# A change to a kernel

A Trainium2 kernel in Tile for eight cores. Each change is traced through the code before it is run; then its result is given, and at the end why.

## The inputs

From the reference program:

~~~python
kernel_name = 'mk_flamingo_gated_d1_seqx_r2_b7317b'
~~~

The reference program's inputs, by name, type and shape, before any split over the cores:

~~~text
x: bfloat16 [16, 224, 512]
ctx_1024: bfloat16 [16, 750, 512]
ctxb_2048x32: bfloat16 [16, 750, 32]
g_xattn: bfloat16 [1]
g_ffn: bfloat16 [1]
L0_xattn_Wq: bfloat16 [512, 512]
L0_xattn_bq: bfloat16 [512]
L0_xattn_Wk: bfloat16 [512, 512]
L0_xattn_bk: bfloat16 [512]
L0_xattn_Wv: bfloat16 [512, 512]
L0_xattn_bv: bfloat16 [512]
L0_xattn_Wo: bfloat16 [512, 512]
L0_xattn_bo: bfloat16 [512]
L0_ffn_router_w: bfloat16 [512, 16]
L0_ffn_wg_r: bfloat16 [16, 512, 128]
L0_ffn_wu_r: bfloat16 [16, 512, 128]
L0_ffn_wd_r: bfloat16 [16, 128, 512]
L0_ffn_wg_s: bfloat16 [2, 512, 256]
L0_ffn_wu_s: bfloat16 [2, 512, 256]
L0_ffn_wd_s: bfloat16 [2, 256, 512]
~~~

## The kernel

This version passes the check below. Parts that the changes do not touch are left out, as marked.

~~~python
import concourse.bass as bass
import concourse.tile as tile
from concourse import mybir
from concourse.masks import make_identity
F32 = mybir.dt.float32
F16 = mybir.dt.float16
BF16 = mybir.dt.bfloat16
I32 = mybir.dt.int32
U32 = mybir.dt.uint32
ALU = mybir.AluOpType
ACT = mybir.ActivationFunctionType
AX = mybir.AxisListType
SCALE = 1.0 / 32.0 ** 0.5
SAFE = 64.0
SAFE2 = (SAFE / SCALE) ** 2
NE = 16
KP = 125
def input_shard_spec():
    b = ("core_a", "core_b", "hbm")
    return {
        "x": (b, None, None),
        "ctx_1024": (b, None, None),
        "ctxb_2048x32": (b, None, None),
    }
def rstd_newton(nc, pool, var, rstd, shape, tag):
    v = pool.tile(shape, F32, name="nv" + tag)
    yi = pool.tile(shape, I32, name="nyi" + tag)
    a = pool.tile(shape, F32, name="na" + tag)
    y = pool.tile(shape, F32, name="ny" + tag)
    nc.vector.tensor_scalar(v[:], var, 1e-5, None, op0=ALU.add)
    nc.vector.tensor_scalar(yi[:], v[:].bitcast(I32), 1, None, op0=ALU.logical_shift_right)
    nc.vector.tensor_scalar(y[:].bitcast(I32), yi[:], -1.0, float(0x5F3759DF), op0=ALU.mult, op1=ALU.add)
    cur = y[:]
    for it in range(2):
        nc.vector.scalar_tensor_tensor(a[:], in0=cur, scalar=-0.5, in1=cur, op0=ALU.mult, op1=ALU.mult)
        nc.vector.tensor_tensor(a[:], a[:], v[:], op=ALU.mult)
        dst = rstd if it == 1 else y[:]
        nc.vector.scalar_tensor_tensor(dst, in0=a[:], scalar=1.5, in1=cur, op0=ALU.add, op1=ALU.mult)
PB = 10
WARM = 9
TS = 64
TSH = 6
NV = 6
NT = NE + NV
NS = NT * TS
NC = NS // 128
NG = (NT + 3) // 4
def kernel(tc, ins, outs):
    nc = tc.nc
    out = outs[0]
    x, ctx, en = ins["x"], ins["ctx_1024"], ins["ctxb_2048x32"]
    from contextlib import ExitStack
    es = ExitStack()
    with es:
        cp = es.enter_context(tc.sbuf_pool(name="const", bufs=1))
        wk = es.enter_context(tc.sbuf_pool(name="work", bufs=2))
        es2 = ExitStack()
        ap_ = es2.enter_context(tc.sbuf_pool(name="attn", bufs=1))
        dp = es.enter_context(tc.tile_pool(name="dram", bufs=1, space=bass.MemoryType.DRAM))
        pp = es.enter_context(tc.psum_pool(name="psA", bufs=1))
        x_sb = ap_.tile([112, 4, 512], BF16, name="x_sb")
        en_sb = ap_.tile([KP, 12, 32], BF16, name="en_sb")
        bt = cp.tile([12, 128], BF16, name="bt")
        bo_bc = ap_.tile([112, 512], BF16, name="bo_bc")
        g_sb = cp.tile([128, 2], BF16, name="g_sb")
        wq = ap_.tile([128, 4, 512], BF16, name="wq")
        wkk = ap_.tile([128, 4, 512], BF16, name="wkk")
        wv = ap_.tile([128, 4, 512], BF16, name="wv")
        wo = cp.tile([128, 4, 512], BF16, name="wo")
        rw = cp.tile([128, 4, 16], BF16, name="rw")
        wgs = cp.tile([128, 2, 4, 256], BF16, name="wgs")
        wus = cp.tile([128, 2, 4, 256], BF16, name="wus")
        wds = cp.tile([128, 4, 512], BF16, name="wds")
        wgr = cp.tile([128, 16, 4, 128], BF16, name="wgr")
        wur = cp.tile([128, 16, 4, 128], BF16, name="wur")
        wdr = cp.tile([128, 16, 512], BF16, name="wdr")
        def ctx_tile(b):
            return ap_.tile([KP, 6, 512], BF16, name="ctx_sb", tag="ctx")
        def load_ctx(b, t):
            for h in range(2):
                nc.sync.dma_start(out=t[:, 3 * h : 3 * h + 3, :], in_=ctx[b].rearrange("(p k) d -> p k d", k=6)[:, 3 * h : 3 * h + 3, :])
        def load_x(b):
            nc.sync.dma_start(out=x_sb[:, 2 * b : 2 * b + 2, :], in_=x[b].rearrange("(i p) d -> p i d", p=112))
        ctx_sb = [ctx_tile(0), None]
        def load_en(b):
            nc.sync.dma_start(out=en_sb[:, b * 6 : b * 6 + 6, :], in_=en[b].rearrange("(p k) d -> p k d", k=6))
        for i, nm in enumerate(["g_xattn", "g_ffn"]):
            nc.scalar.dma_start(out=g_sb[:, i : i + 1], in_=ins[nm][:].partition_broadcast(128))
        load_en(0)
        load_x(0)
        load_ctx(0, ctx_sb[0])
        nc.sync.dma_start(out=wkk[:], in_=ins["L0_xattn_Wk"].rearrange("(p k) n -> p k n", k=4))
        nc.sync.dma_start(out=wq[:], in_=ins["L0_xattn_Wq"].rearrange("(p k) n -> p k n", k=4))
        for i, nm in enumerate(["bq", "bk", "bv"]):
            nc.scalar.dma_start(out=bt[4 * i : 4 * i + 4, :], in_=ins["L0_xattn_" + nm].rearrange("(o p) -> o p", p=128))
        nc.sync.dma_start(out=wv[:], in_=ins["L0_xattn_Wv"].rearrange("(p k) n -> p k n", k=4))
        load_en(1)
        nc.sync.dma_start(out=bo_bc[:], in_=ins["L0_xattn_bo"][:].partition_broadcast(112))
        nc.sync.dma_start(out=wo[:], in_=ins["L0_xattn_Wo"].rearrange("(k p) n -> p k n", p=128))
        def load_late():
            nc.sync.dma_start(out=rw[:], in_=ins["L0_ffn_router_w"].rearrange("(p k) n -> p k n", k=4))
            for n in range(2):
                nc.sync.dma_start(out=wgs[:, n], in_=ins["L0_ffn_wg_s"][n].rearrange("(p k) m -> p k m", k=4))
                nc.sync.dma_start(out=wus[:, n], in_=ins["L0_ffn_wu_s"][n].rearrange("(p k) m -> p k m", k=4))
            nc.sync.dma_start(out=wds[:], in_=ins["L0_ffn_wd_s"].rearrange("n (c p) d -> p (n c) d", p=128))
            for q in range(4):
                s = slice(4 * q, 4 * q + 4)
                nc.sync.dma_start(out=wgr[:, s], in_=ins["L0_ffn_wg_r"][s].rearrange("e (p k) m -> p e k m", k=4))
                nc.sync.dma_start(out=wur[:, s], in_=ins["L0_ffn_wu_r"][s].rearrange("e (p k) m -> p e k m", k=4))
                nc.sync.dma_start(out=wdr[:, s], in_=ins["L0_ffn_wd_r"][s].rearrange("e p d -> p e d"))
            for b in range(1):
                nc.sync.dma_start(out=xs_d[b][:, :].rearrange("(p j) d -> p j d", p=128), in_=zt[:].unsqueeze(1).to_broadcast([128, NS // 128, 512]))
        wz = cp.tile([128, 128], BF16, name="wz")
        nc.vector.memset(wz[:], 0.0)
        idf = cp.tile([128, 128], F32, name="idf")
        make_identity(nc, idf[:])
        idb = cp.tile([128, 128], BF16, name="idb")
        idh = cp.tile([128, 128], F16, name="idh")
        ones_b = cp.tile([128, 32], BF16, name="ones_b")
        nc.vector.memset(ones_b[:], 1.0)
        ones_f = cp.tile([2, 128], F32, name="ones_f")
        nc.vector.memset(ones_f[:], 1.0)
        hm = cp.tile([128, 4], BF16, name="hm")
        nc.vector.memset(hm[:], 0.0)
        for j in range(4):
            nc.vector.memset(hm[32 * j : 32 * j + 32, j : j + 1], 1.0)
        hmf = cp.tile([128, 4], F32, name="hmf")
        nc.vector.tensor_copy(hmf[:], hm[:])
        io_ri = cp.tile([112, 112], I32, name="io_ri")
        nc.gpsimd.iota(io_ri[:], pattern=[[1, 112]], base=0, channel_multiplier=0)
        io_ci = cp.tile([112, 1], I32, name="io_ci")
        nc.gpsimd.iota(io_ci[:], pattern=[[0, 1]], base=0, channel_multiplier=1)
        io_r = cp.tile([112, 112], F32, name="io_r")
        io_c = cp.tile([112, 1], F32, name="io_c")
        tri = cp.tile([112, 112], BF16, name="tri")
        onesm = cp.tile([112, 112], BF16, name="onesm")
        u64 = cp.tile([16, 16], BF16, name="u64")
        u1 = cp.tile([16, 16], BF16, name="u1")
        def route_consts():
            nc.vector.tensor_copy(io_r[:], io_ri[:])
            nc.vector.tensor_copy(io_c[:], io_ci[:])
            nc.vector.memset(onesm[:], 1.0)
            nc.vector.tensor_scalar(tri[:], io_r[:], io_c[:], None, op0=ALU.is_gt)
            nc.vector.tensor_scalar(u64[:], io_r[0:16, 0:16], io_c[0:16], float(TS), op0=ALU.is_gt, op1=ALU.mult)
            nc.vector.tensor_scalar(u1[:], io_r[0:16, 0:16], io_c[0:16], None, op0=ALU.is_ge)
        tg = cp.tile([128, 2], F32, name="tg")
        xnT = ap_.tile([128, 4, 448], F16, name="xnT")
        qT = ap_.tile([128, 4, 448], F16, name="qT")
        kT = ap_.tile([128, 4, 2, 6, 128], F16, name="kT")
        v_sb = ap_.tile([KP, 12, 512], BF16, name="v_sb")
        oT = cp.tile([128, 4, 448], F16, name="oT")
        gate_bc = ap_.tile([128, 2, 750], F16, name="gate_bc")
        bs = ap_.tile([112, 512], F32, name="bs")
        xb = cp.tile([112, 4, 512], F32, name="xb")
        x2 = xb
        xn2T = cp.tile([128, 4, 448], F16, name="xn2T")
        bcol = cp.tile([128, 12], F32, name="bcol")
        flag_i = cp.tile([1, 1], I32, name="flag_i")
        xs_d = [dp.tile([NS, 512], F16, name=f"xs_d{b}") for b in range(1)]
        y_d = [dp.tile([NS, 512], BF16, name=f"y_d{b}") for b in range(1)]
        posu = [cp.tile([112, 4], U32, name=f"posu{b}") for b in range(1)]
        expi = [cp.tile([1, NV], I32, name=f"expi{b}") for b in range(1)]
        w2s = cp.tile([112, 2, 2], F32, name="w2s")
        combT_d = dp.tile([16, 224], F16, name="combT_d")
        comb1 = [None]
        zt = ap_.tile([128, 512], F16, name="zt")
        nc.gpsimd.memset(zt[:], 0.0)
        mx = cp.tile([128, 12], F32, name="mx")
        nc.vector.memset(mx[:], 0.0)
        for d in range(4):
            nc.gpsimd.memset(kT[:, d, :, :, KP:128], 0.0)
        def mmt(shape, dt, name):
            return pp.tile(shape, dt, name=name, tag="mm", bufs=2)
        def sct():
            return pp.tile([128, 2, 512], F32, name="sc", tag="sc", bufs=3)
        def scv(shape, dt, name):
            return pp.tile(shape, dt, name=name, tag="sc", bufs=3)
        gh = wk.tile([KP, 12], F32, name="gh", bufs=1)
        def gate1(b):
            bb = slice(b * 6, b * 6 + 6)
            es_ = wk.tile([KP, 6], F32, name="es_")
            em = wk.tile([KP, 1], F32, name="em")
            nc.vector.tensor_reduce(es_[:], en_sb[:, bb, :], axis=AX.X, op=ALU.add, apply_absolute_value=True)
            nc.vector.tensor_reduce(em[:], es_[:], axis=AX.X, op=ALU.max)
            return es_, em
        def gate1t(em):
            emt = mmt([1, KP], F32, "emt")
            nc.tensor.transpose(emt[:], em[:], idf[0:KP, 0:KP])
            return emt
        def gate2(b, es_, emt):
            em1 = wk.tile([1, 1], F32, name="em1")
            nc.vector.tensor_reduce(em1[:], emt[:], axis=AX.X, op=ALU.max)
            nc.vector.tensor_scalar(em1[:], em1[:], 32e-8, None, op0=ALU.add)
            nc.vector.reciprocal(em1[:], em1[:])
            emb = mmt([KP, 1], F32, "emb")
            nc.tensor.matmul(emb[:], lhsT=ones_f[0:1, 0:KP], rhs=em1[:], start=True, stop=True)
            gt = wk.tile([KP, 6], F32, name="gt")
            nc.vector.tensor_scalar(gt[:], es_[:], emb[:], 0.1, op0=ALU.mult, op1=ALU.is_gt)
            nc.vector.tensor_scalar(gh[:, b * 6 : b * 6 + 6], gt[:], 0.9, 0.1, op0=ALU.mult, op1=ALU.add)
            gw = ap_.tile([KP, 6, 128], F16, name="gw", tag="gw")
            nc.gpsimd.tensor_copy(gw[:], gh[:, b * 6 : b * 6 + 6].unsqueeze(2).to_broadcast([KP, 6, 128]))
            return gw
        def gate3(b, gw):
            for c in range(2):
                gp = mmt([128, 3, KP], F32, "gp")
                for j in range(3):
                    nc.tensor.matmul(gp[:, j, :], lhsT=gw[:, c * 3 + j, :], rhs=idh[0:KP, 0:KP], start=True, stop=True)
                nc.scalar.activation(gate_bc[:, b, c * 375 : c * 375 + 375], gp[:].rearrange("p a c -> p (a c)"), ACT.Copy)
        def ln1a(b):
            mv = wk.tile([112, 2, 2], F32, name="mv", bufs=1)
            for i in range(2):
                st = wk.tile([112, 6], F32, name="st")
                nc.vector.bn_stats(st[:], x_sb[:, 2 * b + i, :])
                nc.vector.bn_aggr(mv[:, i, :], st[:])
            return mv
        def ln1b(b, mv):
            rs = wk.tile([112, 2, 1], F32, name="rs", bufs=1)
            rstd_newton(nc, wk, mv[:, :, 1:2], rs[:], [112, 2, 1], "1")
            xns = []
            for i in range(2):
                xn = wk.tile([112, 512], F16, name="xn")
                nc.vector.tensor_scalar(xn[:], x_sb[:, 2 * b + i, :], mv[:, i, 0:1], rs[:, i, :], op0=ALU.subtract, op1=ALU.mult)
                xns.append(xn)
            return xns
        def ln1_t(b, xns):
            for i in range(2):
                t = 2 * b + i
                tp = mmt([128, 4, 112], F16, "tp")
                for k in range(4):
                    nc.tensor.transpose(tp[:, k, :], xns[i][:].rearrange("p (a k) -> p k a", k=4)[:, k, :], idh[0:112, 0:112])
                nc.scalar.activation(xnT[:, :, t * 112 : t * 112 + 112], tp[:], ACT.Copy)
        def qproj(b):
            for d2 in range(2):
                qp = mmt([128, 2, 224], F32, "qp")
                for j in range(2):
                    for k in range(4):
                        d = d2 * 2 + j
                        nc.tensor.matmul(qp[:, j, :], lhsT=wq[:, k, d * 128 : d * 128 + 128], rhs=xnT[:, k, b * 224 : b * 224 + 224], start=(k == 0), stop=(k == 3))
                for j in range(2):
                    d = d2 * 2 + j
                    nc.vector.tensor_scalar(qT[:, d, b * 224 : b * 224 + 224], qp[:, j, :], bcol[:, d : d + 1], None, op0=ALU.add)
        ctxT = {}
        def ctx_transpose(b, kts):
            if b not in ctxT:
                ctxT[b] = ap_.tile([128, 4, 750], BF16, name="ctxT", tag="ctxT")
            for kt in kts:
                tp = mmt([128, 4, 128], BF16, "tpc")
                for k in range(4):
                    nc.tensor.transpose(tp[:, k, 0:KP], ctx_sb[b][:, kt, :].rearrange("p (a k) -> p k a", k=4)[:, k, :], idb[0:KP, 0:KP])
                dst = ctxT[b][:, :, kt * KP : kt * KP + KP]
                if b == 0 and kt not in (3, 4):
                    nc.scalar.activation(dst, tp[:, :, 0:KP], ACT.Copy)
                else:
                    nc.vector.tensor_copy(dst, tp[:, :, 0:KP])
# ... lines 255 to 267 left out
        def vproj(b, kts):
            for kt in kts:
                vp = mmt([KP, 512], F32, "vp")
                for k in range(4):
                    nc.tensor.matmul(vp[:], lhsT=ctxT[b][:, k, kt * KP : kt * KP + KP], rhs=wv[:, k, :], start=(k == 0), stop=(k == 3))
                if kt == kts[-1]:
                    nc.scalar.activation(v_sb[:, b * 6 + kt, :], vp[:], ACT.Copy)
                else:
                    nc.vector.tensor_copy(v_sb[:, b * 6 + kt, :], vp[:])
        pt = {}
        def scores(b, d, half):
            units = [(0, 0), (0, 1), (1, 0)] if half == 0 else [(1, 1), (2, 0), (2, 1)]
            scs = [sct() for _ in units]
            def mm(u, kk, hh):
                kp_, hp = units[u]
                h, kt = hp * 2 + hh, kp_ * 2 + kk
                nc.tensor.matmul(
                    scs[u][:, hh, kk * 224 : kk * 224 + 224],
                    lhsT=kT[32 * h : 32 * h + 32, d, b, kt, :], rhs=qT[32 * h : 32 * h + 32, d, b * 224 : b * 224 + 224],
                    start=True, stop=True,
                )
# ... lines 289 to 295 left out
            for u, (kp_, hp) in enumerate(units):
                p = ap_.tile([128, 2, 448], BF16, name="p", tag="p", bufs=PB)
# ... lines 298 to 302 left out
            ps = ap_.tile([128, 2, 448], BF16, name="ps", tag="ps", bufs=4)
            nc.gpsimd.tensor_tensor(ps[:], pt[(b, d, 0, hp)][:], pt[(b, d, 1, hp)][:], op=ALU.add)
            pt[(b, d, hp)] = ps
        def pv(b, d):
            acc = mmt([128, 2, 224], F32, "acc")
            def val(kts, hs):
                for kt in kts:
                    for h in hs:
                        p = pt[(b, d, kt // 2, h // 2)]
                        nc.tensor.matmul(
                            acc[32 * h : 32 * h + 32, 0, :], lhsT=v_sb[:, b * 6 + kt, d * 128 + h * 32 : d * 128 + h * 32 + 32],
                            rhs=p[0:KP, h % 2, (kt % 2) * 224 : (kt % 2) * 224 + 224],
                            start=(kt == 0), stop=(kt == 5), skip_group_check=True, tile_position=(0, 32 * h),
                        )
            def den(src, hs, last):
                for kk in range(2):
                    for h in hs:
                        p = pt[(b, d, h // 2)] if src == 3 else pt[(b, d, src, h // 2)]
                        nc.tensor.matmul(
                            acc[32 * h : 32 * h + 32, 1, :], lhsT=ones_b[0:KP, :], rhs=p[0:KP, h % 2, kk * 224 : kk * 224 + 224],
                            start=False, stop=(last and kk == 1), skip_group_check=True, tile_position=(0, 32 * h),
                        )
# ... lines 325 to 336 left out
            r = wk.tile([128, 224], F32, name="r")
# ... lines 338 to 340 left out
        def norms_sq(b):
            qs = ap_.tile([128, 4, 224], BF16, name="qsq")
            nc.gpsimd.tensor_tensor(qs[:], qT[:, :, b * 224 : b * 224 + 224], qT[:, :, b * 224 : b * 224 + 224], op=ALU.mult)
            return qs
        ksqs = {}
        def ksq_(b, d):
            ks = ap_.tile([128, 6, 128], BF16, name="ksq", bufs=3)
            nc.gpsimd.tensor_tensor(ks[:], kT[:, d, b], kT[:, d, b], op=ALU.mult)
            ksqs[(b, d)] = ks
        def norms(b, ds, qs=None):
            nk = mmt([128, 20, 4], F32, "nk")
            for i, d in enumerate(ds):
                for j in range(6):
                    nc.tensor.matmul(nk[:, i * 6 + j, :], lhsT=ksqs[(b, d)][:, j, :], rhs=hm[:], start=True, stop=True)
            if qs is not None:
                for d in range(4):
                    for i in range(2):
                        nc.tensor.matmul(nk[0:112, 12 + d * 2 + i, :], lhsT=qs[:, d, i * 112 : i * 112 + 112], rhs=hm[:], start=True, stop=True)
                nc.vector.tensor_reduce(mx[0:112, b : b + 1], nk[0:112, 12:20, :].rearrange("p a b -> p (a b)"), axis=AX.X, op=ALU.max)
            nc.vector.tensor_reduce(mx[:, 4 + 2 * b + ds[0] // 2 : 5 + 2 * b + ds[0] // 2], nk[:, 0:12, :].rearrange("p a b -> p (a b)"), axis=AX.X, op=ALU.max)
        def bound():
            m1 = wk.tile([128, 2], F32, name="m1", bufs=1)
# ... lines 363 to 367 left out
            m2 = wk.tile([1, 2], F32, name="m2", bufs=1)
            nc.vector.tensor_reduce(m2[:], mxt[:], axis=AX.X, op=ALU.max)
            m3 = wk.tile([1, 1], F32, name="m3", bufs=1)
# ... lines 371 to 373 left out
        bvw = ap_.tile([128, 4, 112], BF16, name="bvw")
        def bias_pre():
            for d in range(4):
                nc.gpsimd.tensor_copy(bvw[:, d, :], bcol[:, 8 + d : 9 + d].to_broadcast([128, 112]))
        def bias_out():
            bp = mmt([112, 512], F32, "bp")
            for d in range(4):
                nc.tensor.matmul(bp[:], lhsT=bvw[:, d, :], rhs=wo[:, d, :], start=(d == 0), stop=(d == 3))
            nc.vector.tensor_tensor(bs[:], bp[:], bo_bc[:], op=ALU.add)
            nc.vector.tensor_scalar(bs[:], bs[:], tg[0:112, 0:1], None, op0=ALU.mult)
        def set_xb(ts):
            for t in ts:
                nc.gpsimd.tensor_tensor(xb[:, t, :], x_sb[:, t, :], bs[:], op=ALU.add)
        def oproj(b, mv2, psf):
            for i in range(2):
                t = b * 2 + i
                op2 = psf([112, 512], F32, "op2")
                for d in range(4):
                    nc.tensor.matmul(op2[:], lhsT=oT[:, d, t * 112 : t * 112 + 112], rhs=wo[:, d, :], start=(d == 0), stop=(d == 3))
                nc.vector.scalar_tensor_tensor(x2[:, t, :], in0=op2[:], scalar=tg[0:112, 0:1], in1=xb[:, t, :], op0=ALU.mult, op1=ALU.add)
                st2 = wk.tile([112, 6], F32, name="st2")
                nc.vector.bn_stats(st2[:], x2[:, t, :])
                nc.vector.bn_aggr(mv2[:, i, :], st2[:])
        def ln2(b, psf):
            mv2 = wk.tile([112, 2, 2], F32, name="mv2")
            rs2 = wk.tile([112, 2, 1], F32, name="rs2")
            oproj(b, mv2, psf)
            rstd_newton(nc, wk, mv2[:, :, 1:2], rs2[:], [112, 2, 1], "2")
            xns = []
            for i in range(2):
                t = b * 2 + i
                xn = wk.tile([112, 512], F16, name="xn2", bufs=4)
                nc.vector.tensor_scalar(xn[:], x2[:, t, :], mv2[:, i, 0:1], rs2[:, i, :], op0=ALU.subtract, op1=ALU.mult)
                xns.append(xn)
            return xns
        def ln2_t(b, xns, psf, act):
            for i in range(2):
                t = b * 2 + i
                tp = psf([128, 4, 112], F16, "tp2")
                for k in range(4):
                    nc.tensor.transpose(tp[:, k, :], xns[i][:].rearrange("p (a k) -> p k a", k=4)[:, k, :], idh[0:112, 0:112])
                if act:
                    nc.scalar.activation(xn2T[:, :, t * 112 : t * 112 + 112], tp[:], ACT.Copy)
                else:
                    nc.vector.tensor_copy(xn2T[:, :, t * 112 : t * 112 + 112], tp[:])
        def router(b, psf):
# ... lines 420 to 424 left out
            lg = wk.tile([112, 2, 16], F32, name="lg")
            nc.vector.tensor_copy(lg[:], lp[:])
            t8 = wk.tile([112, 2, 8], F32, name="t8")
            i8 = wk.tile([112, 2, 8], U32, name="i8")
            nm2 = wk.tile([112, 2, 1], F32, name="nm2")
            ee = wk.tile([112, 2, 16], F32, name="ee")
            zz = wk.tile([112, 2], F32, name="zz")
            e2 = wk.tile([112, 2, 2], F32, name="e2")[:]
# ... lines 433 to 436 left out
            if b == 1:
                dl = wk.tile([112, 2, 18], F32, name="dl")
                ex = wk.tile([112, 2, 18], F32, name="ex")
# ... lines 440 to 450 left out
            sm = wk.tile([112, 2], F32, name="sm2")
# ... lines 452 to 454 left out
            fi = wk.tile([112, 2, 2], F32, name="fi")
            nc.vector.tensor_copy(fi[:], i8[:, :, 0:2])
            if b == 1:
                w2 = wk.tile([112, 2, 2], F32, name="w2")
                nc.vector.tensor_tensor(w2[:], e2, sm[:].unsqueeze(2).to_broadcast([112, 2, 2]), op=ALU.mult)
                comb = wk.tile([112, 2, 16], F32, name="comb")
                c2 = wk.tile([112, 2, 16], F32, name="c2")
# ... lines 462 to 469 left out
            oh = wk.tile([112, 2, 2, 16], BF16, name="oh")
# ... lines 471 to 474 left out
            m = wk.tile([112, 2, 16], BF16, name="m")
            nc.vector.tensor_tensor(m[:], oh[:, :, 0, :], oh[:, :, 1, :], op=ALU.add)
            return oh, m, fi
        def route2(b, m, psf):
            ct = psf([16, 112], F32, "ct")
            for i in range(2):
                nc.tensor.matmul(ct[:], lhsT=m[:, i, :], rhs=onesm[:], start=(i == 0), stop=(i == 1))
            ti = wk.tile([16, 112], I32, name="ti")
            nc.vector.tensor_scalar(ti[:], ct[:], float(TS - 1), None, op0=ALU.add)
            nc.vector.tensor_scalar(ti[:], ti[:], TSH, None, op0=ALU.logical_shift_right)
            tT = wk.tile([16, 112], BF16, name="tT")
            nc.vector.tensor_scalar(tT[:], ti[:], -1.0, 0.0, op0=ALU.add, op1=ALU.max)
            return tT
        def route3(b, oh, m, fi, tT, xns, psf):
# ... lines 489 to 494 left out
            tmp = wk.tile([112, 2, 2, 2, 16], F32, name="tmp")
# ... lines 496 to 500 left out
            pf = wk.tile([112, 2, 4], F32, name="pf")
            nc.vector.tensor_reduce(pf[:].rearrange("p a j -> p (a j)"), tmp[:].rearrange("p a i k e -> p (a i k) e"), axis=AX.X, op=ALU.add)
            r_, q_ = pf[:, 0, :], pf[:, 1, :]
            d_ = wk.tile([112, 4], F32, name="d_")
# ... lines 505 to 510 left out
            for i in range(2):
                for k in range(2):
                    j = 2 * i + k
                    r = nc.gpsimd.indirect_dma_start(
                        out=xs_d[b][:, :], out_offset=bass.IndirectOffsetOnAxis(ap=posu[b][:, j : j + 1], axis=0), in_=xns[i][:], in_offset=None
                    )
# ... lines 517 to 519 left out
            ec = wk.tile([1, NV, 16], F32, name="ec")
# ... lines 521 to 523 left out
            ef = wk.tile([1, NV], F32, name="ef")
            nc.vector.tensor_reduce(ef[:], ec[:], axis=AX.X, op=ALU.add)
            nc.vector.tensor_scalar(expi[b][:], ef[:], float(NE - 1), None, op0=ALU.min)
        def router2(b, comb, psf):
            cT = psf([16, 2, 112], F32, "cT")
            for i in range(2):
                nc.tensor.transpose(cT[:, i, :], comb[:, i, :], idf[0:112, 0:112])
            cs = wk.tile([16, 224], F16, name="cs")
            nc.vector.tensor_copy(cs[:], cT[:].rearrange("p a b -> p (a b)"))
            nc.sync.dma_start(out=combT_d[:, :], in_=cs[:])
            nc.sync.dma_start(out=comb1[0][:], in_=combT_d[:, :].partition_broadcast(128))
        def shared0(gu):
            for w, ws in enumerate((wgs, wus)):
                for j in range(2):
                    for k in range(4):
                        nc.tensor.matmul(gu[:, w, j * 224 : j * 224 + 224], lhsT=ws[:, 0, k, j * 128 : j * 128 + 128], rhs=xn2T[:, k, 0:224], start=(k == 0), stop=(k == 3))
        with tc.manual_schedule(engines={mybir.EngineType.PE, mybir.EngineType.DVE, mybir.EngineType.Activation}):
            wps = scv([128, 512], F32, "wps")
            def warm(n):
                for i in range(n):
                    nc.tensor.matmul(wps[:, 0:128], lhsT=wz[:], rhs=wz[:], start=True, stop=True)
# ... lines 545 to 567 left out
            load_late()
        with tc.manual_schedule(engines={mybir.EngineType.PE, mybir.EngineType.DVE}):
            qproj(0)
            qs0 = norms_sq(0)
# ... lines 572 to 587 left out
            emt1 = gate1t(em1_)
        with tc.manual_schedule(engines={mybir.EngineType.PE}):
            scores(0, 2, 0)
            ctx_transpose(1, range(3))
# ... lines 592 to 638 left out
        with tc.If(flag > 0):
            fb = sct()
            with tc.sbuf_pool(name="fb", bufs=1) as fp:
                with tc.For_i(0, 4, 1) as dd, tc.For_i(0, 2, 1) as bb, tc.For_i(0, 2, 1) as qq:
                    qd = fp.tile([128, 112], F16, name="qd")
                    nc.vector.tensor_copy(qd[:], qT[:, bass.ds(dd, 1), bass.ds(bb * 224 + qq * 112, 112)].rearrange("p a t -> p (a t)"))
                    of = fp.tile([128, 112], F32, name="of")
                    for j in range(4):
                        qm = fp.tile([128, 112], F16, name="qm")
# ... lines 648 to 656 left out
                        nm = fp.tile([112, 1], F32, name="nm")
                        nc.vector.tensor_reduce(nm[:], spv, axis=AX.XYZ, op=ALU.max)
                        nc.vector.tensor_scalar(nm[:], nm[:], -SCALE, None, op0=ALU.mult)
                        pe = fp.tile([112, 2, 3, KP], F32, name="pe")
                        sm = fp.tile([112, 1], F32, name="sm")
                        nc.scalar.activation(pe[:], spv, ACT.Exp, bias=nm[:], scale=SCALE, accum_out=sm[:])
                        nc.vector.reciprocal(sm[:], sm[:])
                        pn = fp.tile([112, 750], F16, name="pn")
# ... lines 665 to 668 left out
                        pts = fp.tile([KP, 6, 112], F16, name="pts")
# ... lines 670 to 688 left out
        with tc.sbuf_pool(name="ffn", bufs=1, reuse_waits="tile") as fpool:
            every = [fpool.tile([112, 8, 512], BF16, name=f"every{t}") for t in range(4)]
# ... lines 691 to 694 left out
            comb1[0] = fpool.tile([128, 16, 224], F16, name="comb1")
            for e in range(NE):
                chunks.append((lambda k, e=e: wgr[:, e, k, :], lambda k, e=e: wur[:, e, k, :], wdr[:, e, :], e))
            class Ffn:
                def __init__(self, t0, nt, nc_=1):
                    self.nc_ = nc_
                    self.t0, self.nt, self.b = t0, nt, t0 // 2
                    self.g = 4 // nt
                    self.pend = []
                    self.accs = None
                    self.nd = 0
                def down(self):
                    if self.accs is None:
                        self.accs = [mmt([112, 512], F32, "ac") for i in range(self.nc_)]
                    h, cs_ = self.pend.pop(0)
                    for c in range(self.nc_):
                        self.part(c, h, cs_)
                    self.nd += 1
                def part(self, c, h, cs_):
                    w = 512 // self.nc_
                    for j, ci in enumerate(cs_):
                        nc.tensor.matmul(
                            self.accs[c][:, 0:w], lhsT=h[:, j, :], rhs=chunks[ci][2][:, c * w : c * w + w],
                            start=(ci == 0), stop=(ci == 19),
                        )
                def grp(self, gi, lag=2):
                    c0, g, b = gi * self.g, self.g, self.b
                    n = self.nt * 112
                    xs = slice(self.t0 * 112, self.t0 * 112 + n)
                    cs0 = (self.t0 % 2) * 112
                    gu = sct()
                    for w in range(2):
                        for j in range(g):
                            for k in range(4):
                                nc.tensor.matmul(gu[:, w, j * n : j * n + n], lhsT=chunks[c0 + j][w](k), rhs=xn2T[:, k, xs], start=(k == 0), stop=(k == 3))
                    sg = fpool.tile([128, g, n], F16, name="sg", tag="sg", bufs=4)
                    nc.scalar.activation(sg[:].rearrange("p a c -> p (a c)"), gu[:, 0, 0:448], ACT.Silu)
                    h = fpool.tile([128, g, n], F16, name="h", tag="h", bufs=6)
                    e = chunks[c0][3]
                    s2 = sg
                    if e is not None:
                        s2 = fpool.tile([128, g, n], F16, name="s2", tag="s2", bufs=4)
                        nc.vector.tensor_tensor(s2[:], sg[:], comb1[0][:, e : e + g, cs0 : cs0 + n], op=ALU.mult)
                    nc.vector.tensor_tensor(h[:].rearrange("p a c -> p (a c)"), gu[:, 1, 0:448], s2[:].rearrange("p a c -> p (a c)"), op=ALU.mult)
                    self.pend.append((h, [c0 + j for j in range(g)]))
                    if len(self.pend) > lag:
                        self.down()
                def finish(self):
                    while self.pend:
                        self.down()
                    mines = []
                    for i in range(self.nt):
                        t = self.t0 + i
                        mine = fpool.tile([112, 512], BF16, name=f"mine{t}")
                        nc.vector.scalar_tensor_tensor(mine[:], in0=self.accs[i][:], scalar=tg[0:112, 1:2], in1=x2[:, t, :], op0=ALU.mult, op1=ALU.add)
                        mines.append((t, mine))
                    return mines
                def finish_halves(self, cc):
                    t = self.t0
                    hs, self.pend = self.pend, []
                    mine = [fpool.tile([112, 256], BF16, name=f"mineh{c}") for c in range(2)]
                    ev = [every[t][:, :].rearrange("p r d -> p (r d)")[:, c * 2048 : c * 2048 + 2048].rearrange("p (r d) -> p r d", r=8) for c in range(2)]
                    for c in range(2):
                        cols = slice(c * 256, c * 256 + 256)
                        for h, cs_ in hs:
                            self.part(c, h, cs_)
                        nc.vector.scalar_tensor_tensor(mine[c][:], in0=self.accs[c][:, 0:256], scalar=tg[0:112, 1:2], in1=x2[:, t, cols], op0=ALU.mult, op1=ALU.add)
                    for c in range(2):
                        send(cc, cc.sems[3 + c], ev[c], mine[c][:], outv(t)[:, :, c * 256 : c * 256 + 256])
            class Shared:
                def __init__(self, b):
                    self.b = b
                    self.pend = []
                    self.accs = None
                    self.nd = 0
                def down(self):
                    if self.accs is None:
                        self.accs = [mmt([112, 512], F32, "ac") for i in range(2)]
                    h, cs_ = self.pend.pop(0)
                    for i in range(2):
                        for j, ci in enumerate(cs_):
                            nc.tensor.matmul(
                                self.accs[i][:], lhsT=h[:, j, i * 112 : i * 112 + 112], rhs=chunks[ci][2],
                                start=(self.nd == 0 and j == 0), stop=(self.nd == 1 and j == 1),
                            )
                    self.nd += 1
                def grp(self, gi, gu=None):
                    c0, xs = gi * 2, slice(self.b * 224, self.b * 224 + 224)
                    if gu is None:
                        gu = sct()
                        for w in range(2):
                            for j in range(2):
                                for k in range(4):
                                    nc.tensor.matmul(gu[:, w, j * 224 : j * 224 + 224], lhsT=chunks[c0 + j][w](k), rhs=xn2T[:, k, xs], start=(k == 0), stop=(k == 3))
                    sg = fpool.tile([128, 448], F16, name="sg", tag="sg", bufs=4)
                    nc.scalar.activation(sg[:], gu[:, 0, 0:448], ACT.Silu)
                    h = fpool.tile([128, 2, 224], F16, name="h", tag="h", bufs=6)
                    nc.vector.tensor_tensor(h[:].rearrange("p a c -> p (a c)"), gu[:, 1, 0:448], sg[:], op=ALU.mult)
                    self.pend.append((h, [c0, c0 + 1]))
            class Sparse:
                def __init__(self, b):
                    self.b = b
                    self.xs = fpool.tile([128, NC, 512], F16, name="xs", tag="xs", bufs=1)
                    self.xsT = fpool.tile([128, 4, NS], F16, name="xsT", tag="xsT", bufs=1)
                    self.pend = []
                    self.nd = 0
                    v = xs_d[b][:, :].rearrange("(c p) d -> p c d", p=128)
                    for c0 in range(0, NC, 4):
                        c1 = min(NC, c0 + 4)
                        nc.sync.dma_start(out=self.xs[:, c0:c1, :], in_=v[:, c0:c1, :])
                    self.wov = fpool.tile([128, NV, 3, 512], BF16, name="wov", tag="wov", bufs=1)
                    for j in range(NV):
                        e = nc.values_load(
                            expi[b][0:1, j : j + 1], engines=(mybir.EngineType.SP,), min_val=0, max_val=NE - 1,
                            skip_runtime_bounds_check_because="the index is a count of compares (at least 0) clamped to NE - 1",
                        )
                        for w, nm in enumerate(("wg_r", "wu_r")):
                            nc.sync.dma_start(out=self.wov[:, j, w, :], in_=ins["L0_ffn_" + nm][bass.ds(e, 1)].rearrange("o (p k) m -> p (o k m)", k=4))
                        nc.sync.dma_start(out=self.wov[:, j, 2, :], in_=ins["L0_ffn_wd_r"][bass.ds(e, 1)].rearrange("o p d -> p (o d)"))
                def gw_(self, w, t, k):
                    if t < NE:
                        return (wgr, wur)[w][:, t, k, :]
                    return self.wov[:, t - NE, w, k * 128 : k * 128 + 128]
                def dw_(self, t):
                    return wdr[:, t, :] if t < NE else self.wov[:, t - NE, 2, :]
                def tr(self, g):
                    cs_ = [c for c in (2 * g, 2 * g + 1) if c < NC]
                    tp = scv([128, 2, 1024], F16, "tpx")
                    for j, c in enumerate(cs_):
                        for k in range(4):
                            nc.tensor.transpose(tp[:, j, k * 128 : k * 128 + 128], self.xs[:, c, :].rearrange("p (a k) -> p k a", k=4)[:, k, :], idh[:])
                    n = len(cs_)
                    dst = self.xsT[:, :, cs_[0] * 128 : cs_[0] * 128 + n * 128].rearrange("p k (j s) -> p j k s", j=n)
                    src = tp[:, 0:n, 0:512].rearrange("p j (k s) -> p j k s", k=4)
                    if g % 2 == 0:
                        nc.scalar.activation(dst, src, ACT.Copy)
                    else:
                        nc.vector.tensor_copy(dst, src)
                def grp(self, g):
                    ts = [t for t in range(4 * g, 4 * g + 4) if t < NT]
                    n = len(ts) * TS
                    gu = sct()
                    for j, t in enumerate(ts):
                        for w in range(2):
                            for k in range(4):
                                nc.tensor.matmul(
                                    gu[:, w, j * TS : j * TS + TS], lhsT=self.gw_(w, t, k), rhs=self.xsT[:, k, t * TS : t * TS + TS], start=(k == 0), stop=(k == 3)
                                )
                        self.y(1 if len(ts) == 4 else 2)
                    sg = fpool.tile([128, 448], F16, name="sg", tag="sg", bufs=4)
                    nc.scalar.activation(sg[:, 0:n], gu[:, 0, 0:n], ACT.Silu)
                    h = fpool.tile([128, 2, 224], F16, name="h", tag="h", bufs=6)
                    hv = h[:].rearrange("p a c -> p (a c)")
                    nc.vector.tensor_tensor(hv[:, 0:n], gu[:, 1, 0:n], sg[:, 0:n], op=ALU.mult)
                    self.pend += [(hv[:, j // 2 * 128 : j // 2 * 128 + 128], t) for j, t in enumerate(ts)]
                def y(self, n):
                    for _ in range(n):
                        if not self.pend or (self.nd == 0 and len(self.pend) < 8):
                            return
                        hv, t = self.pend.pop(0)
                        j = t % 2
                        if j == 0:
                            self.ys = fpool.tile([128, 512], BF16, name="ys", tag="ys", bufs=6)
                        yp = mmt([128, 512], F32, "yp")
                        nc.tensor.matmul(yp[:], lhsT=hv, rhs=self.dw_(t), start=True, stop=True)
                        rows = slice(j * TS, j * TS + TS)
                        if j == 0:
                            nc.scalar.activation(self.ys[rows, :], yp[rows, :], ACT.Copy)
                        else:
                            nc.vector.tensor_copy(self.ys[rows, :], yp[rows, :])
                            r0 = (t - 1) * TS
                            nc.sync.dma_start(out=y_d[self.b][r0 : r0 + 128, :], in_=self.ys[:])
                        self.nd += 1
                def combine(self):
                    b = self.b
                    ygs = []
                    for i in range(2):
                        for k in range(2):
                            yg = fpool.tile([112, 512], BF16, name=f"yg{i}{k}")
                            j = 2 * i + k
                            nc.gpsimd.indirect_dma_start(
                                out=yg[:], out_offset=None, in_=y_d[b][:, :], in_offset=bass.IndirectOffsetOnAxis(ap=posu[b][:, j : j + 1], axis=0)
                            )
                            ygs.append(yg)
                    for i in range(2):
                        for k in range(2):
                            t = 2 * b + i
                            nc.vector.scalar_tensor_tensor(x2[:, t, :], in0=ygs[2 * i + k][:], scalar=w2s[:, i, k : k + 1], in1=x2[:, t, :], op0=ALU.mult, op1=ALU.add)
            def add_shared(sh):
                for i in range(2):
                    t = 2 * sh.b + i
                    nc.vector.scalar_tensor_tensor(x2[:, t, :], in0=sh.accs[i][:], scalar=tg[0:112, 1:2], in1=x2[:, t, :], op0=ALU.mult, op1=ALU.add)
            def final(b, sh=None):
                mines = []
                for i in range(2):
                    t = 2 * b + i
                    mine = fpool.tile([112, 512], BF16, name=f"mine{t}")
                    if sh is None:
                        nc.vector.tensor_copy(mine[:], x2[:, t, :])
                    else:
                        nc.vector.scalar_tensor_tensor(mine[:], in0=sh.accs[i][:], scalar=tg[0:112, 1:2], in1=x2[:, t, :], op0=ALU.mult, op1=ALU.add)
                    mines.append((t, mine))
                return mines
            def outv(t):
                return out.rearrange("(r b) (i p) d -> b i p r d", b=2, p=112)[t // 2, t % 2]
            def send(cc, sem, ev, mine, dst):
                inc = cc.remote_dma_broadcast_einops(ev, mine, remote_sem=sem, repeat="R p c -> S p R c")
                cc.wait_inc(sem, inc, acquire=[ev])
                nc.sync.dma_start(out=dst, in_=ev)
            with tc.manual_schedule(engines={mybir.EngineType.PE, mybir.EngineType.Pool}):
                s0, f2, f3 = Shared(0), Ffn(2, 1), Ffn(3, 1, 2)
                nc.scalar.preload_act_table_set("silu_and_others")
                xn2_1 = ln2(1, mmt)
                s0.grp(0, gu0)
                p0 = Sparse(0)
                s0.grp(1)
                s0.down()
                s0.down()
                p0.tr(0)
                p0.tr(1)
                p0.grp(0)
                ln2_t(1, xn2_1, scv, True)
                add_shared(s0)
                cb1 = router(1, scv)
                p0.tr(2)
                p0.grp(1)
                p0.tr(3)
                p0.grp(2)
                p0.tr(4)
                for g in range(3, NG):
                    p0.grp(g)
                    if g == 3:
                        router2(1, cb1, scv)
                    if g + 2 < NG:
                        p0.tr(g + 2)
                p0.y(2)
                f2.grp(0, 9)
                p0.y(3)
                f2.grp(1, 9)
                p0.y(3)
                p0.combine()
                m0 = final(0)
                for gi in range(2, 5):
                    f2.grp(gi)
                with tc.collective(replica_groups=[list(range(8))], shared_outs=[ev[:] for ev in every], sems=5) as cc:
                    for t, mine in m0:
                        send(cc, cc.sems[t], every[t][:], mine[:], outv(t))
                    f3.grp(0, 4)
                    for t, mine in f2.finish():
                        send(cc, cc.sems[t], every[t][:], mine[:], outv(t))
                    for gi in range(1, 5):
                        f3.grp(gi)
                    f3.finish_halves(cc)
~~~

## The check

Each version is built for the chip and then run in the instruction-level simulator with its race detector on. The run must end, and the outputs must be finite and agree with the reference within bounds. A version can fail by a data race, a semaphore race, a deadlock, NaN or inf, wrong values, a read of memory that it has not written, or a refusal by the build. The simulator fills memory that was never written with NaN and refuses most reads of bytes that still belong to an earlier tile. Tile gives a tile its slot at its first write; tiles of one tag take their slots in the order in which the code first writes them, while other ready work may be reordered; a deadlock over slots is found when the kernel is built.

## Change 1, to the kernel above

~~~diff
--- before.py
+++ after.py
@@ -2,6 +2,7 @@
 import concourse.tile as tile
 from concourse import mybir
 from concourse.masks import make_identity
+from concourse.replica_groups import get_cc_xor_peer_info
 F32 = mybir.dt.float32
 F16 = mybir.dt.float16
 BF16 = mybir.dt.bfloat16
@@ -898,8 +899,16 @@
             def outv(t):
                 return out.rearrange("(r b) (i p) d -> b i p r d", b=2, p=112)[t // 2, t % 2]
             def send(cc, sem, ev, mine, dst):
-                inc = cc.remote_dma_broadcast_einops(ev, mine, remote_sem=sem, repeat="R p c -> S p R c")
-                cc.wait_inc(sem, inc, acquire=[ev])
+                for arm in tc.SwitchCoreId([mybir.EngineType.Pool], n=256):
+                    r = arm.logical % 8
+                    to = get_cc_xor_peer_info(arm.logical, r, node_id_4=arm.node_id_4)
+                    cc.remote_dma(ev[:, r, :], mine, remote_sem=sem, pid=to.peer_pid, routing_id=to.peer_routing_id, dma_engine_mask=to.peer_dma_mask)
+                    if r == 0:
+                        base = arm.logical
+                        inc = 0
+                        for q in range(8):
+                            inc += bin(get_cc_xor_peer_info(base + q, q, node_id_4=arm.node_id_4).peer_dma_mask).count("1")
+                        cc.wait_inc(sem, inc, acquire=[ev])
                 nc.sync.dma_start(out=dst, in_=ev)
             with tc.manual_schedule(engines={mybir.EngineType.PE, mybir.EngineType.Pool}):
                 s0, f2, f3 = Shared(0), Ffn(2, 1), Ffn(3, 1, 2)
~~~

### Trace

1. Hunks in the diff's order.
 - Import hunk: adds `get_cc_xor_peer_info`. It touches no buffer.
 - `send` hunk, removed: `remote_dma_broadcast_einops(ev, mine, ..., repeat="R p c -> S p R c")` and the unconditional `cc.wait_inc(sem, inc, acquire=[ev])`.
 - `send` hunk, added: a `tc.SwitchCoreId([mybir.EngineType.Pool], n=256)` with one `cc.remote_dma` per arm into `ev[:, r, :]`, and a `cc.wait_inc` only under `if r == 0`.
 - Touched: `every0..3`, the `mine` and `mineh` tiles as sources, and `cc.sems[0..4]`. The last line, `nc.sync.dma_start(out=dst, in_=ev)`, is kept and stands outside the arms. No tile, tag or PSUM bank is added.

2. Shapes of the new operands.
 - Whole tiles: `every[t]` is [112, 8, 512], so `ev[:, r, :]` is [112, 512] in BF16, and `mine` is [112, 512] in BF16. They match.
 - Halves: `ev[c]` takes columns `c*2048` to `c*2048+2047` of the flat 4096 and views them as r=8, d=256, so `ev[:, r, :]` is [112, 256], and `mine[c]` is [112, 256].
 - Partitions come from dim 0 alone, and r is a plain element offset, 512 or 256 times r. The largest is r=7: 3584 to 4095 in the whole case, and 1792 to 2047 within a half. In bounds.
 - Both operands are SBUF tiles of one dtype, so no cast and no PSUM access is asked of the DMA. This closes.

3. Who sends to whom? `r = arm.logical % 8` and `to = get_cc_xor_peer_info(arm.logical, r, ...)`. By its name and arguments the function gives the peer at logical XOR r. By hand, for the group 0..7:
 - logical 0, r 0: 0^0 = 0.
 - logical 1, r 1: 1^1 = 0.
 - logical 3, r 3: 3^3 = 0.
 - logical 7, r 7: 7^7 = 0.
 - For a group starting at 8, logical 13 has r 5 and 13^5 = 8.
 
 Every arm therefore names the first core of its group. The count in the r=0 arm agrees: it asks for the peers of `base + q` at distance q for q from 0 to 7, all of which are `base`. The old string gave S, every receiving core, all R slots. The new code gives slots 0 to 7 to one core and no slot to the other seven.

4. Does the semaphore count on the receiving core match? `inc` adds the set bits of `peer_dma_mask` for the eight senders, and each sender passes that same mask in its own `cc.remote_dma`.
 - If a sender's used engines each post one increment, the sum is what core 0 receives for one `send`.
 - The Trainium skill's DMA page says each participating engine's last descriptor is a strongly ordered +1 that lands after that engine's data, and that only the full total means all data has landed. The wait asks for the full sum, so on core 0 the eight slots are in place when it passes.
 - The exact increment of a remote DMA is the builder's and is not printed; the loop treats it as one per mask bit.

5. Can increments of different sends meet one wait? Sends use `cc.sems[0]` and `[1]` for m0 (t=0, 1), `cc.sems[2]` for `f2.finish()` (t=2), and `cc.sems[3]` and `[4]` for the two halves of t=3. That is five sends on five semaphores, with `sems=5`. No semaphore carries two transfers. This closes on core 0. On the other cores the same five semaphores receive nothing and are not waited on, so no wait there can be satisfied wrongly or hang for want of data.

6. Could the missing waits deadlock? An arm with r from 1 to 7 issues one remote DMA and goes on. Core 0 waits for eight senders, itself among them, and no sender waits on core 0 for data except through the readiness handling of `tc.collective`, which is not printed. No cycle is visible.

7. Sources: is `mine` finished before the remote DMA? `final(0)` writes m0's tiles with `tensor_copy`, `f2.finish` writes t=2 and `finish_halves` writes `mineh0` and `mineh1`, each before its `send` in the code. Tile tracks that access. All five tiles have separate names, so none is overwritten while its DMA reads. This closes.

8. Who writes `ev` before `nc.sync.dma_start(out=dst, in_=ev)` on each core?
 - Core 0: the eight remote writes of step 3, with the wait of step 4 in front.
 - Core 1: its arm writes slot 1 in core 0's `every`, not in its own. No other core names core 1 as peer. The printed lines hold no memset or copy into any `every` tile, which are made by `fpool.tile([112, 8, 512], BF16, ...)` and named only as `shared_outs` and in the sends.
 - Core 4 and core 7: the same.
 
 On seven cores the final SP load of all 8 slots, 112 partitions by 8192 bytes for t=0, reads an `every` tile that nobody has written under that name. The wait removed from those arms went with the data removed.

9. Is the stray read harmless because the output is wanted from one core only? `outv(t)` addresses all r of `out` on every core, so the kernel does make a full copy per core, and which copies are compared is not stated. The read itself is executed on every core whatever is compared, since it stands after the switch. The check lists a read of memory the kernel has not written as a failure in itself, so this does not close.

10. What do the unwritten bytes hold? `every` is the first allocation of pool "ffn", and the attention pool `ap_` has its own `ExitStack`, `es2`, which suggests that its bytes are given back before "ffn" opens; the closing line is among those left out. If so, the bytes still belong to an earlier tile such as `x_sb` or `wq` on cores 1 to 7, and the simulator refuses the read. If the bytes are fresh, they are NaN. The first send, t=0, meets it first on either reading.

11. Weighing. Shapes, counts and semaphores close for core 0. The missing writer on seven of eight cores follows from the XOR in step 3 and does not depend on the schedule. The forecast is a read of unwritten or earlier-tile bytes at the store of t=0. A pass remains possible only if those seven cores' reads are neither refused nor compared.

Verdict before the run: it reads memory that it has not written, or goes out of bounds (chance of passing: 21 in 100).

### Result

The version read memory that it had not written, or went out of bounds.

~~~text
concourse.bass_interp.WorkerFailure: Worker process crashed during simulation: 2 (exit code 1), 4 (exit code 1), 5 (exit code 1), 6 (exit code 1), 7 (exit code 1), 8 (exit code 1)
Worker 2 raised RuntimeError: Attempt to read data for sbuf tensor every0_2047 (id: 256) accessed memory that's potentially conflicting with
- x_sb_108 (line 62, id: 6)
- en_sb_109 (line 63, id: 7)
- bo_bc_111 (line 65, id: 9)
- wq_113 (line 67, 
~~~

## Trying a fix

Step 8 found it, step 10 the refusal: `every0_2047` is unwritten on worker 2 and conflicts with `x_sb_108`, `en_sb_109`, `bo_bc_111` and `wq_113`; the list is cut. Each core must send its slot to all eight peers and announce its own incoming count.

~~~diff
--- before.py
+++ after.py
@@ -902,12 +902,10 @@
                 for arm in tc.SwitchCoreId([mybir.EngineType.Pool], n=256):
                     r = arm.logical % 8
-                    to = get_cc_xor_peer_info(arm.logical, r, node_id_4=arm.node_id_4)
-                    cc.remote_dma(ev[:, r, :], mine, remote_sem=sem, pid=to.peer_pid, routing_id=to.peer_routing_id, dma_engine_mask=to.peer_dma_mask)
-                    if r == 0:
-                        base = arm.logical
-                        inc = 0
-                        for q in range(8):
-                            inc += bin(get_cc_xor_peer_info(base + q, q, node_id_4=arm.node_id_4).peer_dma_mask).count("1")
-                        cc.wait_inc(sem, inc, acquire=[ev])
+                    inc = 0
+                    for q in range(8):
+                        to = get_cc_xor_peer_info(arm.logical, q, node_id_4=arm.node_id_4)
+                        cc.remote_dma(ev[:, r, :], mine, remote_sem=sem, pid=to.peer_pid, routing_id=to.peer_routing_id, dma_engine_mask=to.peer_dma_mask)
+                        inc += bin(get_cc_xor_peer_info(arm.logical ^ q, q, node_id_4=arm.node_id_4).peer_dma_mask).count("1")
+                    cc.wait_inc(sem, inc, acquire=[ev])
                 nc.sync.dma_start(out=dst, in_=ev)
             with tc.manual_schedule(engines={mybir.EngineType.PE, mybir.EngineType.Pool}):
~~~

For fixed q, XOR pairs the cores, so eight values of q reach every core once and fill all eight slots of its `ev`. Each arm sums the mask bits of its eight senders, and the store after the join waits for that count. The new risk is the eightfold number of DMAs in 256 arms, and a count that differs from one increment per mask bit. The symmetry makes a pass the likelier outcome. Chance of passing: 77 in 100.

The patched version passed the check.

The run confirms that with `for q in range(8)` every core's store reads written slots, and that the count of one increment per mask bit holds in the simulator; the patched version was not run on a chip. The patch cures the fault and keeps the switch and `cc.remote_dma`. It gives up the single send per arm and the `if r == 0` around the wait. `send` is the one place that the patch mends. Which cores' copies are compared stays open.

## Why change 1 failed

The rule is in the check: no read of memory that the version has not written, and the simulator refuses most reads of bytes that still belong to an earlier tile. The removed broadcast had protected the store, since it filled all the slots on every receiving core.

`wait_inc` could not stand in for it. It only declares a count, and the join pads the other arms up to the largest, so the store goes ahead on the seven cores without data. The message lists six crashed workers (2, 4, 5, 6, 7 and 8); that seven cores lack a writer follows from step 3, not from that list.

On a chip (not run) the seven cores would likely store leftover bytes into their own copies, with core 0 unaffected; only the checker objects, unless those copies are used, which no printed line shows.

The trace in hindsight. Steps 3 and 8 decided it. False words: step 5, the semaphores on other cores "receive nothing and are not waited on"; the join pads the other arms up to the largest count, and the store after the join waits for it. Step 8, "The wait removed from those arms went with the data removed", fails for the same reason. So does step 5's conclusion that "no wait there can be satisfied wrongly": on those cores the padding meets the store's wait without any data. Step 6's "missing waits" are not missing either, since the store after the join keeps its wait on every core. In the same step "Core 0 waits for eight senders" is loose: `cc.wait_inc` holds no engine here, and the store of `ev` waits for the count. Step 8's "final SP load" is a store from `ev` to `out`. Step 10 rested on a left-out closing of `es2`; the message settles it for earlier tiles. Step 9's doubt about the compared copies stays open, since the patched version fills the slots on all cores. Step 3 rests on the function's name, and the pass of the patched version, which relies on the same XOR, bears it out; that pass also bears out step 4's one increment per mask bit.

To carry over. When an all-to-all broadcast is replaced by per-core sends, work out each arm's destination and check that, on every core that runs the later read, the sends together write every part of the receive buffer that is read.
